# A change to a kernel

A Trainium2 kernel in raw Bass. Each change is traced through the code before it is run; then its result is given, and at the end why.

## The inputs

From the reference program:

~~~python
kernel_name = 'mk_conv_preact_d4_conv_nchw48_r2_64373b'
~~~

The reference program's inputs, by name, type and shape:

~~~text
x: float32 [4, 48, 128, 128]
L0_conv_qkv_w: float32 [144, 48, 1, 1]
L0_conv_dw_w: float32 [144, 1, 3, 3]
L0_conv_proj_w: float32 [48, 48, 1, 1]
L0_conv_temperature: float32 [1, 1, 1]
L1_conv_down_w: float32 [48, 48, 5]
L1_conv_down_b: float32 [48]
L1_conv_right_w: float32 [48, 48, 5]
L1_conv_right_b: float32 [48]
L1_conv_left_w: float32 [48, 48, 5]
L1_conv_left_b: float32 [48]
L2_conv_down_w: float32 [48, 48, 5]
L2_conv_down_b: float32 [48]
L2_conv_right_w: float32 [48, 48, 5]
L2_conv_right_b: float32 [48]
L2_conv_left_w: float32 [48, 48, 5]
L2_conv_left_b: float32 [48]
L3_conv_W1: float32 [48, 16]
L3_conv_b1: float32 [16]
L3_conv_gamma: float32 [8]
L3_conv_beta: float32 [8]
L3_conv_dw_w: float32 [8, 1, 3, 3]
L3_conv_dw_b: float32 [8]
L3_conv_pw_w: float32 [8, 8, 1, 1]
L3_conv_pw_b: float32 [8]
L3_conv_W2: float32 [8, 48]
L3_conv_b2: float32 [48]
~~~

## The kernel

This version passes the check below. Parts that the changes do not touch are left out, as marked.

~~~python
from contextlib import ExitStack
import concourse.bass as bass
from concourse import mybir
ALU = mybir.AluOpType
ACT = mybir.ActivationFunctionType
AX = mybir.AxisListType.X
F32 = mybir.dt.float32
ds = bass.ds
NB, C, H, W = 4, 48, 128, 128
HALF = 64
P = HALF + C
LO, HI = slice(0, C), slice(HALF, P)
K2, J2 = H // 2, W // 2
SUB = K2 * J2
IMG = 2 * SUB
COLS = NB * IMG
BN = 512
NSTAT = IMG // BN
GN_EPS = 1e-5
NORM_FLOOR_SQ = 1e-24
IN_ROWS = 16
IN_COLS = IN_ROWS * W
LOADS = H // IN_ROWS
BLK = 8
NBLK = K2 // BLK
# ... lines 26 to 30 left out
CHUNK = 2048
NCH = COLS // CHUNK
PER = IMG // CHUNK
VCH = 2
V_COLS = 5120
TOK = 48
HID = 16
G = HID // 2
TCOLS = H * W * C // 128
TPAIRS = TCOLS // (2 * TOK)
GROUPS = TPAIRS // 4
GW = W + 2
WQ = 16
NQ = W // WQ
LN_EPS = 1e-5
TWO = 2
# ... lines 47 to 55 stand in the diff
N_BAND = G * 3 * 5
ATT_LINKS = 8
MLP_LINKS = 10
EARLY = 10
class Chain:
    def __init__(self, eng, sem):
        self.eng, self.sem, self.links, self.turn = eng, sem, 0, None
    def enter(self, turn, rate):
        self.turn, self.rate, self.first = turn, rate, self.links
    def leave(self, turns):
        assert self.links == self.first + self.rate, (self.links - self.first, self.rate)
        self.links, self.turn = self.first + turns * self.rate, None
    def link(self, ins):
        ins.then_inc(self.sem, 1)
        self.links += 1
        self.eng.wait_ge(self.sem, self.links if self.turn is None else self.turn * self.rate + self.links)
def build(nc, x, qkv_t, v_w, dw_t, dw_v, proj_t, temp, scan_w, scan_b,
          w1, b1, gamma, beta, gdw, gdw_b, gpw_t, gpw_b, w2, b2,
          ident_c, group_half_c, group_flat_c, saved, flat, out):
    with ExitStack() as ctx:
        def sb(name, shape):
            return ctx.enter_context(nc.sbuf_tensor(name, shape, F32))
        def sem(name):
            return ctx.enter_context(nc.semaphore(name))
# ... lines 80 to 86 stand in the diff
        gn_off = sb("gn_off", [128, NB])
        gn_sq = sb("gn_sq", [128, NB])
        gn_var = sb("gn_var", [128, NB])
        gn_std = sb("gn_std", [128, NB])
        gn_scale = sb("gn_scale", [128, NB])
        gn_shift = sb("gn_shift", [128, NB])
        live_row = sb("live_row", [P, 1])
# ... lines 94 to 100 stand in the diff
        image_n = image[0:P, :].rearrange("p (g n b) -> p g b n", g=2, b=2)
        def cut(at, dims, parts=128):
            n = 1
            for m in dims:
                n *= m
            v = work[0:parts, at:at + n]
            if len(dims) == 2:
                v = v.rearrange("p (a b) -> p a b", a=dims[0])
# ... lines 109 to 115 stand in the diff
        at = 8 * ZSUB
        qkv_sb = cut(at, [3 * C], P)
        at += 3 * C
        qk_w = [cut(at + i * 6 * QK, [3, 2, QK], P) for i in range(2)]
# ... lines 120 to 134 left out
        ones = cut(at + 6 * C, [C], QK)
        at += 7 * C
        dwv_sb, temp_sb, col = cut(at, [9], C), cut(at + 9, [1], C), cut(at + 10, [8], QK)
        at += 18
        zero_row = cut(at, [J2], P)
# ... lines 140 to 173 stand in the diff
        bank_gram, bank_small, bank_wt = bank[2], bank[3], bank[4]
        bank_out = bank[5:7]
        bank_gn = bank[7]
# ... lines 177 to 179 left out
        s_gate_zero = sem("s_gate_zero")
# ... lines 181 to 187 left out
        s_stat = sem("s_stat")
        s_dve = sem("s_dve")
        s_gn_v = sem("s_gn_v")
        s_gn_mm = sem("s_gn_mm")
        s_gn_std = sem("s_gn_std")
        s_gn = sem("s_gn")
# ... lines 194 to 212 left out
        s_tail = sem("s_tail")
        s_back = [sem(f"s_back{i}") for i in range(PER)]
        s_kept_v = sem("s_kept_v")
# ... lines 216 to 223 stand in the diff
        s_xt_p = sem("s_xt_p")
        s_xt_a = sem("s_xt_a")
        s_xt_v = sem("s_xt_v")
        s_hid = sem("s_hid")
        s_gelu = sem("s_gelu")
        s_hid_t = sem("s_hid_t")
        s_hid_a = sem("s_hid_a")
        s_hid_v = sem("s_hid_v")
# ... lines 232 to 238 left out
        s_add = sem("s_add")
        s_res3 = [sem(f"s_res3_{i}") for i in range(2)]
        s_b2 = sem("s_b2")
# ... lines 242 to 250 left out
        SCANS = [(True, False, 0, False), (False, False, 0, True), (True, True, 1, False), (False, True, 2, False)]
        def line(g, along_w, at):
            return image_l[:, g, at % 2, :, at // 2, :] if along_w else image_l[:, g, at % 2, at // 2, :, :]
# ... lines 254 to 264 stand in the diff
        TAPS = [(LO, 0, 0, 1), (LO, 1, 0, 0), (HI, 0, 0, 2), (HI, 1, 0, 1), (LO, 1, 1, 2), (HI, 0, 1, 0)]
        def conv_rows(sub):
            return [(0, 1, -1), (1, 0, 0), (2, 1, 0)] if sub == 0 else [(0, 0, 0), (1, 1, 0), (2, 0, 1)]
        @block.sync
        def _(sp):
            rows = x.rearrange("b c h w -> b c (h w)")
            sp.wait_ge(s_gap, 2)
            with sp.Fori(0, NB) as b:
                with sp.Fori(0, LOADS // 2) as q:
                    for m in range(2):
                        sp.wait_ge(s_split, b * LOADS + q * 2 + m + 1)
                        src = rows[ds(b, 1), :, ds(q * 2 * IN_COLS + m * IN_COLS, IN_COLS)]
                        sp.dma_start(rows_in[m][LO, :], src.rearrange("b c n -> (b c) n")).then_inc(s_load[m], 16)
# ... lines 278 to 287 left out
            for dst, src in gate_consts:
                sp.dma_start(dst, src).then_inc(s_gate_w, 16)
            sp.wait_ge(s_scan_w, 1)
# ... lines 291 to 305 left out
            sp.wait_ge(s_x1, TWO + 2 * 2 * NBLK)
            for half, rows in enumerate((LO, HI)):
                sp.dma_start(saved[0][half, :, 0:2 * IMG], image[rows, 0:2 * IMG]).then_inc(s_save[0], 16)
            for i in range(SAVES):
                sp.wait_ge(s_x1, TWO + (NB - 1) * 2 * NBLK + (i + 1) * 2 * NBLK // SAVES)
                for half, rows in enumerate((LO, HI)):
                    dst, src = (v.rearrange("p (s n) -> p s n", s=2)[:, :, i * IMG // SAVES:(i + 1) * IMG // SAVES]
                                for v in (saved[0][half, :, 2 * IMG:], image[rows, 2 * IMG:]))
                    sp.dma_start(dst, src).then_inc(s_save[1], 16)
            sp.wait_ge(s_save[0], 32)
            sp.wait_ge(s_save[1], 32 * SAVES)
            sp.wait_ge(s_back_gap, KEPT)
            def bring(c):
                for half, rows in enumerate((LO, HI)):
                    sp.dma_start(back[c % PER][rows, :],
                                 saved[0][half, :, c * CHUNK:(c + 1) * CHUNK]).then_inc(s_back[c % PER], 16)
            def save_columns(b, c0, c1):
                for half, rows in enumerate((LO, HI)):
                    sp.dma_start(saved[1][half, :, b * IMG + c0:b * IMG + c1],
                                 image[rows, b * IMG + c0:b * IMG + c1]).then_inc(s_keep[b // 2], 16)
            for c in range(PER):
                bring(c)
            for b in range(NB - 1):
                for m in range(PER):
                    if m < VCH:
                        sp.wait_ge(s_kept_v, b * VCH + m + 1)
                    else:
                        sp.wait_ge(s_kept_p, b * (PER - VCH) + m - VCH + 1)
                    bring((b + 1) * PER + m)
                save_columns(b, 0, IMG)
            sp.wait_ge(s_kept_v, NB * VCH)
            save_columns(NB - 1, 0, VCH * CHUNK)
            sp.wait_ge(s_kept_p, NB * (PER - VCH))
            save_columns(NB - 1, VCH * CHUNK, IMG)
# ... lines 340 to 368 stand in the diff
                    sp.dma_start(grid_out[b][:, part, :],
                                 toks[:, b, :].rearrange("p (c w) -> p c w", c=C)[:, part, :]).then_inc(s_out, 16)
            sp.wait_ge(s_out, 32 * NB)
        @block.gpsimd
        def _(pool):
            pool_chain = Chain(pool, s_pool)
            def ms(v, value):
                pool_chain.link(nc.gpsimd.memset(v, value))
# ... lines 377 to 379 left out
            for m in range(2):
                nc.gpsimd.memset(rows_in[m][32:HALF, :], 0.0).then_inc(s_gap, 1)
# ... lines 382 to 400 left out
            for m in range(KEPT):
                nc.gpsimd.memset(kept[m][32:HALF, :], 0.0).then_inc(s_back_gap, 1)
            pool.wait_ge(s_back_gap, KEPT)
            pool.wait_ge(s_const, 16 * N_CONST)
            pool.wait_ge(s_gate_w, 16 * N_GATE)
            n = 0
            for c in range(G):
                for dx in range(3):
                    for dy in range(3):
                        tap = gdw_sb[:, c * 9 + dy * 3 + dx:c * 9 + dy * 3 + dx + 1]
                        if dy:
                            pool.wait_ge(s_band, n)
                            ins = nc.gpsimd.tensor_scalar(band_tmp[dy - 1], identp[:, dy:dy + 128], tap, None, ALU.mult)
                            ins.then_inc(s_band, 1)
                            pool.wait_ge(s_band, n + 1)
                            nc.gpsimd.tensor_tensor(band[:, c * 3 + dx, :], band[:, c * 3 + dx, :], band_tmp[dy - 1],
                                                    ALU.add).then_inc(s_band, 1)
                            n += 2
                        else:
                            nc.gpsimd.tensor_scalar(band[:, c * 3 + dx, :], identp[:, 0:128], tap, None,
                                                    ALU.mult).then_inc(s_band, 1)
                            n += 1
            assert n == N_BAND
            pool.wait_ge(s_band, N_BAND)
            pool.wait_ge(s_swap, 6 * K2 + 1)
            for g in range(2):
                pool.wait_ge(s_state[g], PASSES * STEPS + 1)
            with pool.Fori(0, NB) as b:
                for m in range(VCH, PER):
# ... lines 430 to 469 stand in the diff
                      (v_sb, v_w), (dwv_sb, dw_v), (proj_sb, proj_t), (temp_sb, temp.partition_broadcast(C))]
            assert len(consts) == N_CONST
            for dst, src in consts:
                act.dma_start(dst, src).then_inc(s_const, 16)
            def split(c):
                m, b, k0 = c % 2, c // LOADS, c % LOADS * BLK
                act.wait_ge(s_load[m], 32 * (c // 2 + 1))
                src = rows_in[m].rearrange("p (k s j q) -> p s k j q", k=BLK, s=2, j=J2)[:, :, :, :, 0]
# ... lines 478 to 486 stand in the diff
                    kk0, rows = 1 - sub, BLK + 1
                    top = isinstance(n, int) and n == 0 and sub == 1
                    bottom = isinstance(n, int) and n == NBLK - 1 and sub == 0
                    if top or bottom:
                        o = sub * ZSUB + (0 if top else BLK + 1) * J2
# ... lines 492 to 503 left out
            def norms(b):
                act.wait_ge(s_sm_v, 5 * b + 1)
                nc.scalar.activation(col[:, 2:3], col[:, 1:2], ACT.Sqrt).then_inc(s_sm_a, 1)
# ... lines 507 to 510 left out
            act.wait_ge(s_gn, 1)
# ... lines 512 to 519 left out
            act.wait_ge(s_gn, 2)
# ... lines 521 to 558 left out
            def normalise(layer, b, c0, c1):
                act.wait_ge(s_gn, 2 * layer + 3 + b // 2)
# ... lines 561 to 572 left out
            def exchange(along_w, i, n):
                def part(rows, s):
# ... lines 575 to 577 left out
                nc.scalar.copy(swap_tmp[HI], part(LO, 1)).then_inc(s_swap, 1)
                own_wait(act, s_swap, n + 2)
                nc.scalar.copy(part(LO, 1), part(HI, 0)).then_inc(s_swap, 1)
                own_wait(act, s_swap, n + 3)
                nc.scalar.copy(part(HI, 0), swap_tmp[HI]).then_inc(s_swap, 1)
            for layer in range(2):
# ... lines 584 to 608 left out
                with act.Fori(0, K2 - 1) as i:
                    for g in range(2):
                        own_wait(act, s_prod[g], 2 * i + (prod0 + 2))
                    exchange(True, K2 - 1 - i, 3 * i + n0)
# ... lines 613 to 631 stand in the diff
                    nc.scalar.activation(hid_t[:, i * 512:(i + 1) * 512], bank[2 + i][:, :], ACT.Gelu).then_inc(s_gelu, 1)
                act.wait_ge(s_gelu, b * 5 + 4)
                nc.scalar.activation(hid_t, hid_t, ACT.Gelu).then_inc(s_gelu, 1)
            def take_turned(b, first, dst):
                for i in range(2):
                    act.wait_ge(s_gt_p, b * 8 + (first + i))
                    nc.scalar.copy(dst[:, i * 512:(i + 1) * 512], bank[i][:, :]).then_inc(s_gt_a, 1)
            def mlp(b, more):
                for i in range(2):
                    act.wait_ge(s_hid_t, b * 4 + (i + 1))
                    nc.scalar.copy(*hidden_views(i)).then_inc(s_hid_a, 1)
                for g in range(0, 4 if more else 0, 2):
                    take_tokens(b + 1, g)
                act.wait_ge(s_ln, b * 2 + 1)
                nc.scalar.activation(s4, s3, ACT.Sqrt).then_inc(s_ln_a, 1)
                for g in range(4, EARLY if more else 0, 2):
                    take_tokens(b + 1, g)
                act.wait_ge(s_ln, b * 2 + 2)
                nc.scalar.copy(n_pad[:, :, 1:1 + W].rearrange("p c (q w) -> p q c w", q=NQ),
                               spm.rearrange("p (q c w) -> p q c w", q=NQ, c=G)).then_inc(s_ln_a, 1)
                take_turned(b, 1, n_t)
                for g in range(EARLY, GROUPS if more else 0, 2):
                    take_tokens(b + 1, g)
# ... lines 655 to 665 stand in the diff
        def _(pe):
            mm = nc.tensor.matmul
            def group_sums(r, parts, groups, c0=0, c1=NB, which=(0, 1)):
                for i in which:
                    pe.wait_ge(s_gn_v, 3 * r + 1 + i)
                    mm(bank_gn[0:parts, i * NB + c0:i * NB + c1], groups, (mean_var[:, :, 0], gn_sq[:, :])[i][0:parts, c0:c1],
                       start=True, stop=True).then_inc(s_gn_mm, 1)
            pe.wait_ge(s_const, 16 * N_CONST)
            group_sums(0, P, group_half[:, :], 0, 1)
            pe.wait_ge(s_wts, 1)
            def query_keys(stages, pairs, slots, gram_free, packed):
# ... lines 677 to 697 left out
                def gram_pair(i):
                    pe.wait_ge(s_qk_sb, pairs + (i + 1 + TWO))
# ... lines 700 to 713 left out
            def key_norms(b):
                own_wait(pe, s_sm_v, 5 * b + 2)
                mm(bank_small[0:C, 0:C], ones, gram_d[:, C:QK], start=True, stop=True).then_inc(s_sm_t, 1)
            def mixing(b):
                own_wait(pe, s_sm_v, 5 * b + 4)
                mm(bank_small[0:C, 64:64 + C], probs_n, proj_sb, start=True, stop=True).then_inc(s_sm_t, 1)
# ... lines 720 to 762 left out
            def step(layer, done, scan, n):
# ... lines 764 to 766 left out
                for g in range(2):
# ... lines 768 to 772 left out
                    mm(dst[:, 0:J2 - 1, :], wt[:, 2], src[:, 1:J2, :], start=False, stop=True).then_inc(s_prod[g], 1)
            for layer in range(2):
# ... lines 775 to 780 left out
                for scan in range(PASSES):
                    if scan == 2:
# ... lines 783 to 790 stand in the diff
                        pe.wait_ge((s_xt_a, s_xt_v)[g % 2], b * (GROUPS // 2) + g // 2)
# ... lines 792 to 798 stand in the diff
                    if after and g % 8 == 0:
                        pe.wait_ge((s_hid_a, s_hid_v)[g // 8], b * 2)
                    lanes = slice(g % 4 * 2 * HID, (g % 4 + 1) * 2 * HID)
                    last = mm(bank[2 + g // 4][lanes, :], w1_sb, x_t[g % 2][0:97, :], start=True, stop=True)
# ... lines 803 to 808 left out
            def mlp(b, more):
# ... lines 810 to 815 left out
                if more:
                    pe.wait_ge(s_xn, b + 2)
# ... lines 818 to 824 left out
                pe.wait_ge(s_add, b * 2 * NQ + TWO)
# ... lines 826 to 848 left out
                for f in range(2):
                    for q in range(NQ):
                        if q % 4 == 0 and f == 0:
                            pe.wait_ge(s_gt_a, b * 4 + (q // 4 + 3))
                        pe.wait_ge(s_add, b * 2 * NQ + (f * NQ + q + 1))
                        mm(bank[6 + q % 2][:, 0:TOK // 2 * WQ], g_t[:, q * 128:(q + 1) * 128],
                           w2_k[:, f * TOK // 2:(f + 1) * TOK // 2, :].rearrange("p a b -> p (a b)"),
                           start=True, stop=True).then_inc(s_proj, 1)
# ... lines 857 to 865 stand in the diff
            link = chain.link
            v = nc.vector
            stat6 = stats[:, :].rearrange("p (b n) -> p b n", b=NB)
            def take_stats(parts, b, c, src):
# ... lines 870 to 877 stand in the diff
                    last.then_inc(s_gn_v, 1)
                if 1 in which:
                    dve.wait_ge(s_gn_mm, 2 * r + 1)
                    link(v.tensor_copy(gn_mean[p, c], bank_gn[p, c]))
                    link(v.tensor_tensor(gn_off[p, c], mean_var[p, c, 0], gn_mean[p, c], ALU.subtract))
                    link(v.tensor_tensor(gn_sq[p, c], gn_off[p, c], gn_off[p, c], ALU.mult))
# ... lines 884 to 893 stand in the diff
                        v.tensor_scalar(gn_shift[p, c], gn_shift[p, c], one_row, None, ALU.add).then_inc(s_gn, 1)
                    else:
                        v.scalar_tensor_tensor(out=gn_shift[p, c], in0=gn_mean[p, c], scalar=-1.0, in1=gn_scale[p, c],
                                               op0=ALU.mult, op1=ALU.mult).then_inc(s_gn, 1)
                    dve.wait_ge(s_gn, r + 1)
            v.memset(bank_out[0][:, :], 0.0)
            v.memset(bank_out[1][:, :], 0.0)
            v.memset(gn_std[:, :], 1.0)
# ... lines 902 to 907 stand in the diff
                    v.tensor_tensor(qk_w[buf][rows, dy, pos, :], qkv_sb[rows, 0:QK], dw_sb[rows, dy * 3 + dx, 0:QK],
                                    ALU.mult)
            for side, dx in ((0, 0), (1, 2)):
                for dy, rows in enumerate((LO, HI)):
# ... lines 912 to 916 left out
            def x_stats(c):
                dve.wait_ge(s_split, c + 1 + TWO)
# ... lines 919 to 922 left out
                last.then_inc(s_stat, 1)
            for c in range(LOADS):
                x_stats(c)
            dve.wait_ge(s_stat, 1 + LOADS)
            group_norm(0, P, NSTAT, 0, 1)
            def take_pair(pairs, i):
                dve.wait_ge(s_qk, pairs + (i + 1 + 4))
                dve.wait_ge(s_gram, pairs + (i + 1))
                v.tensor_copy(qk_sb[i % 2], bank[i % 2][:, 0:4 * QK]).then_inc(s_qk_sb, 1)
            def softmax_step(b, t):
                if t == 0:
                    dve.wait_ge(s_gram, b * PAIRS + (PAIRS + TWO))
# ... lines 935 to 938 left out
                elif t == 1:
                    dve.wait_ge(s_sm_a, 2 * b + 1)
                    link(v.reciprocal(col[:, 3:4], col[:, 2:3]))
                    v.tensor_scalar(gram_d, ident[0:QK, 0:QK], col[:, 3:4], None, ALU.mult).then_inc(s_sm_v, 1)
                elif t == 2:
# ... lines 944 to 948 left out
                    v.tensor_scalar(col[0:C, 5:6], col[0:C, 4:5], -1.0, None, ALU.mult).then_inc(s_sm_v, 1)
                elif t == 3:
                    dve.wait_ge(s_sm_a, 2 * b + 2)
                    link(v.reciprocal(col[0:C, 7:8], col[0:C, 6:7]))
                    v.tensor_scalar(probs_n, probs, col[0:C, 7:8], None, ALU.mult).then_inc(s_sm_v, 1)
# ... lines 954 to 974 left out
            def add_block(b, n, staged, between=None):
                for sub in range(2):
# ... lines 977 to 980 left out
                    v.tensor_tensor(dst, dst, bank_out[sub][0:P, :], ALU.add).then_inc(s_x1, 1)
                    dve.wait_ge(s_x1, b * 2 * NBLK + 2 * n + (sub + 1 + TWO))
# ... lines 983 to 986 left out
            for i in range(PAIRS):
# ... lines 988 to 990 left out
                if i == PAIRS - 3:
                    dve.wait_ge(s_stat, X_STATS)
# ... lines 993 to 1003 left out
            for b in range(NB - 2):
# ... lines 1005 to 1008 left out
                add_block(b, NBLK - 1, None, lambda: pack(b * 2 * NBLK + 3 * NBLK, 0)).then_inc(s_stat, 1)
            take_all(NB - 2)
            dve.wait_ge(s_stat, X_STATS + 2)
            for n in range(NBLK):
# ... lines 1013 to 1016 left out
                if n == NBLK - 1:
                    last.then_inc(s_stat, 1)
# ... lines 1019 to 1026 left out
            last.then_inc(s_stat, 1)
            def step(layer, done, scan, n):
# ... lines 1029 to 1031 left out
                for g in range(2):
                    dve.wait_ge(s_prod[g], done + (layer * PASSES * STEPS + 1))
                    prod = bank[g][0:P, 0:2 * J2].rearrange("p (j b) -> p j b", b=2)
                    v.tensor_tensor(line(g, along_w, at), prod, line(g, along_w, src), ALU.add).then_inc(s_state[g], 1)
            for layer in range(2):
                if layer:
                    for pair in range(2):
                        for u in range(2 * pair, 2 * pair + 2):
                            for m in range(VCH):
                                dve.wait_ge(s_back[m], u * 32 + 32)
                                dst = image[0:P, u * IMG + m * CHUNK:u * IMG + (m + 1) * CHUNK]
                                v.tensor_tensor(dst, dst, back[m], ALU.add).then_inc(s_kept_v, 1)
                            for m in range(PER):
                                if m < VCH:
                                    dve.wait_ge(s_kept_v, VCH * u + (m + 1))
                                else:
                                    dve.wait_ge(s_kept_p, (PER - VCH) * u + (m - VCH + 1))
# ... lines 1049 to 1052 left out
                            last.then_inc(s_stat, 1)
                        if pair == 0:
                            dve.wait_ge(s_stat, X_STATS + NB + 2)
                            group_norm(4, P, NSTAT, 0, 2)
                dve.wait_ge(s_stat, X_STATS + (1 + layer) * NB)
# ... lines 1058 to 1065 left out
                for scan in range(PASSES):
                    for n in range(STEPS):
                        step(layer, scan * STEPS + n, scan, n)
# ... lines 1069 to 1092 stand in the diff
            dev_v = dev.rearrange("p (w f) -> p w f", f=G)
            dev2_v = dev2.rearrange("p (w f) -> p w f", f=G)
# ... lines 1095 to 1101 stand in the diff
                v.tensor_copy(x_t[1][0:96, :], bank[1][0:96, :]).then_inc(s_xt_v, 1)
            def row_norm(b, i):
                if i == 0:
# ... lines 1105 to 1112 left out
                elif i == 1:
                    link(v.tensor_tensor(dev2, dev, dev, ALU.mult))
                    link(v.tensor_reduce(s2, dev2_v, AX, ALU.add))
                    v.tensor_scalar(s3, s2, 1.0 / G, LN_EPS, ALU.mult, ALU.add).then_inc(s_ln, 1)
                elif i == 2:
                    dve.wait_ge(s_ln_a, 2 * b + 1)
                    link(v.reciprocal(s5, s4))
                    link(v.tensor_tensor(dev2_v, dev_v, s5.unsqueeze(2).to_broadcast(per_w), ALU.mult))
                elif i == 3:
                    link(v.tensor_tensor(dev2_v, dev2_v, gam_sb.unsqueeze(1).to_broadcast(per_w), ALU.mult))
                    v.tensor_tensor(spm_v.rearrange("p q c w -> p q w c"),
# ... lines 1124 to 1136 stand in the diff
                    v.tensor_tensor(chm_v[:, 4 * i:4 * i + 4],
                                    bank[i][:, :].rearrange("p (q c w) -> p q c w", q=4, c=G),
                                    pwb_sb.unsqueeze(1).unsqueeze(3).to_broadcast(q4), ALU.add).then_inc(s_pw_used, 1)
                for i in range(2):
                    c4 = [128, NQ, 4, WQ]
                    link(v.tensor_tensor(spm_v[:, :, 4 * i:4 * i + 4, :],
                                         bank[6 + i][:, :].rearrange("p (c q w) -> p q c w", c=4, q=NQ),
                                         dwb_sb[:, 4 * i:4 * i + 4].unsqueeze(1).unsqueeze(3).to_broadcast(c4),
                                         ALU.add))
                dve.wait_ge(s_pw_used, 2 * b + 2)
                link(v.tensor_tensor(chm, chm, spm, ALU.mult))
                if more:
                    take_tokens(b + 1, EARLY + 1)
                v.tensor_tensor(chm_v, chm_v, x1.rearrange("p (q w) c -> p q c w", q=NQ), ALU.mult)\
                    .then_inc(s_gate, 1)
                for g in range(EARLY + 3, GROUPS if more else 0, 2):
                    take_tokens(b + 1, g)
                if even_more:
                    affine(b + 2)
                dve.wait_ge(s_b2, b + 1)
                for f in range(2):
                    for q in range(NQ):
                        dve.wait_ge(s_proj, b * 2 * NQ + (f * NQ + q + 1))
                        dst = toks[:, ds(b, 1), :].rearrange("p b (c w) -> p (b c) w", c=C)
# ... lines 1161 to 1178 stand in the diff
    from concourse.bass_utils import run_bass_kernel_spmd as run
    nc = bacc.Bacc("TRN2", target_bir_lowering=False, num_devices=1)
# ... lines 1181 to 1208 left out
    flat = nc.dram_tensor("flat_rows", (NB, C * H * W), F32).ap()
# ... lines 1210 to 1213 left out
~~~

## The check

Each version is built for the chip and then run in the instruction-level simulator with its race detector on. The run must end, and the outputs must be finite and agree with the reference within bounds. A version can fail by a data race, a semaphore race, a deadlock, NaN or inf, wrong values, a read of memory that it has not written, or a refusal by the build. The simulator fills memory that was never written with NaN and refuses most reads of bytes that still belong to an earlier tile.

## Change 1, to the kernel above

~~~diff
--- before.py
+++ after.py
@@ -47,9 +47,11 @@
 ONE = C
 X_STATS = 1 + NB * LOADS
 SLOTS = (0, 2, 5, 8, 11, 14)
-N_CONST = 11
+N_CONST = 10
 SAVES = 4
 KEPT = 5
+WORK = 13488
+SLICE = 6
 RAW_SAVED = ((32, 32 * SAVES), (64, 96))
 N_GATE = 6 + 2 * G
 N_SCAN_DMA = 6 * 2 + 6 * 10
@@ -80,7 +82,7 @@
         image = sb("image", [128, COLS])
         identp = sb("identp", [128, 130])
         group_half = sb("group_half", [P, P])
-        group_flat = sb("group_flat", [128, 128])
+        group_tok = sb("group_tok", [P, 128])
         stats = sb("stats", [128, NB * NSTAT * 6])
         mean_var = sb("mean_var", [128, NB, 2])
         gn_mean = sb("gn_mean", [128, NB])
@@ -94,7 +96,7 @@
         scan_wt = sb("scan_wt", [P, 6, 3, P])
         band = sb("band", [128, 3 * G, 128])
         gates = sb("gates", [128, 8 * G + 9 * G])
-        work = sb("work", [128, 13300])
+        work = sb("work", [128, WORK])
         ident = identp[:, 1:129]
         one_row = ident[0:P, ONE:ONE + 1]
         image_l = image[0:P, :].rearrange("p (g s k j b) -> p g s k j b", g=2, s=2, k=K2, b=2)
@@ -109,7 +111,7 @@
             elif len(dims) == 3:
                 v = v.rearrange("p (a b c) -> p a b c", a=dims[0], b=dims[1])
             return v
-        rows_in = [band[0:P, :, :].rearrange("p a b -> p (a b)")[:, 0:IN_COLS], cut(13300 - IN_COLS, [IN_COLS], P)]
+        rows_in = [band[0:P, :, :].rearrange("p a b -> p (a b)")[:, 0:IN_COLS], cut(WORK - IN_COLS, [IN_COLS], P)]
         blk_z = [cut(i * 2 * ZSUB, [2 * ZSUB], P) for i in range(2)]
         blk_n = [cut((2 + i) * 2 * ZSUB, [2 * ZSUB], P) for i in range(2)]
         blk_2 = [r.rearrange("p (e s n) -> p e s n", e=2, s=2) for r in rows_in]
@@ -140,34 +142,36 @@
         at += J2
         qk_sb = [cut(at + i * 4 * C * 2, [4 * C * 2]) for i in range(2)]
         at += 16 * C
-        assert at <= 13300 - IN_COLS, at
-        back = [cut(i * CHUNK, [CHUNK], P) for i in range(PER)]
-        kept = back + [cut((PER + i) * CHUNK, [CHUNK], P) for i in range(KEPT - PER)]
-        nat = cut(KEPT * CHUNK, [CHUNK], P)
-        swap_tmp = cut((PER + 2) * CHUNK, [2, 64, 2], P)
-        toks = image[:, 0:NB * TCOLS].rearrange("p (b n) -> p b n", b=NB)
-        xn = image[:, NB * TCOLS:NB * TCOLS + TCOLS]
-        hid = image[:, COLS - 2048:COLS]
+        assert at <= WORK - IN_COLS, at
+        nat = cut(0, [CHUNK], P)
+        at = WORK - KEPT * CHUNK
+        kept = [cut(at + i * CHUNK, [CHUNK], P) for i in range(KEPT)]
+        back = kept[0:PER]
+        swap_tmp = cut(at - 256, [2, 64, 2], P)
+        toks = image[:, :].rearrange("p (b n) -> p b n", b=NB)[:, :, 0:TCOLS]
+        hid = image[:, TCOLS:IMG]
         x_t = [cut(i * 512, [512]) for i in range(2)]
-        at = 1024
+        n_pad = cut(1024, [G, GW])
+        at = 1024 + G * GW
         w1_sb = cut(at, [2 * HID], 97)
         at += 2 * HID
         pw_k = cut(at, [G, WQ])
         at += 128
         w2_k = cut(at, [TOK, WQ])
         at += TOK * WQ
-        n_pad = cut(at, [G, GW])
-        at += G * GW
+        assert at <= WORK - KEPT * CHUNK, at
+        at = WORK - KEPT * CHUNK
         hid_t = cut(at, [2048])
         at += 2048
         dev, dev2, n_t, g_t, chm, spm = (cut(at + i * 1024, [1024]) for i in range(6))
         at += 6 * 1024
         s1, s2, s3, s4, s5 = (cut(at + i * 128, [128]) for i in range(5))
         at += 5 * 128
-        assert at <= 13300, at
+        assert at <= WORK, at
         gdw_sb = gates[:, 0:72]
         gam_sb, bet_sb, dwb_sb, pwb_sb, pwr_sb = (gates[:, 72 + 8 * i:80 + 8 * i] for i in range(5))
         band_tmp = [sb(f"band_tmp{i}", [128, 128])[:, :] for i in range(2)]
+        pick = band_tmp[0][:, 0:WQ]
         w2r_sb = sb("w2r_sb", [128, TOK])
         b2_sb = sb("b2_sb", [128, TOK])
         bank = [ctx.enter_context(nc.psum_tensor(f"bank{i}", [128, 512], F32)) for i in range(8)]
@@ -216,8 +220,8 @@
         s_kept_p = sem("s_kept_p")
         s_x2 = [sem(f"s_x2_{i}") for i in range(KEPT)]
         s_res = sem("s_res")
-        s_nat = sem("s_nat")
-        s_flat = [sem(f"s_flat{g}") for g in range(2)]
+        s_first = [sem(f"s_first{g}") for g in range(2)]
+        s_flat = [[sem(f"s_flat{g}{i}") for i in range(2)] for g in range(2)]
         s_tok = [sem(f"s_tok{b}") for b in range(NB)]
         s_band = sem("s_band")
         s_xn = sem("s_xn")
@@ -254,11 +258,18 @@
         def step_at(forward, n):
             return (n, n + 1) if forward else (STEPS - n, STEPS - 1 - n)
         def rows_home(t):
+            if t == 0:
+                return nat.rearrange("p (b n) -> p b n", b=2)
+            g, n = (t - 1) // NBLK, (t - 1) % NBLK
+            v = image[0:P, g * 2 * IMG:(g + 1) * 2 * IMG].rearrange("p (b n) -> p b n", b=2)
+            return v[:, :, n * 2 * BN:(n + 1) * 2 * BN]
+        lines = flat.rearrange("b (c k q w) -> q b c k w", c=C, k=K2, q=2)
+        def send_rows(queue, t, parity):
             g, n = t // NBLK, t % NBLK
-            if n == 0:
-                return nat.rearrange("p (b n) -> p b n", b=2)
-            v = image[0:P, g * 2 * IMG:(g + 1) * 2 * IMG].rearrange("p (b n) -> p b n", b=2)
-            return v[:, :, (n - 1) * 2 * BN:n * 2 * BN]
+            for i in range(2):
+                queue.dma_start(lines[parity, 2 * g + i, :, n * BLK:(n + 1) * BLK, :],
+                                rows_home(t)[(LO, HI)[parity], i, :].rearrange("p (k w) -> p k w", k=BLK))\
+                    .then_inc(s_flat[g][i] if n else s_first[g], 16)
         def hidden_views(i):
             return (hid[:, i * 512:(i + 1) * 512].rearrange("p (g t c) -> p t g c", g=4, t=4),
                     bank[2 + i][:, :].rearrange("p (t g c) -> p t g c", t=4, g=4))
@@ -340,29 +351,46 @@
             sp.wait_ge(s_keep[0], 64)
             sp.wait_ge(s_keep[1], 96)
             halves = saved[1].rearrange("w c (g s n) -> c w g s n", g=2, s=2)
-            for t in range(2 * NBLK):
-                if t >= KEPT:
-                    sp.wait_ge(s_res, t - KEPT + 1)
+            def bring_kept(t):
                 g, n = t // NBLK, t % NBLK
                 for parity, rows in enumerate((LO, HI)):
                     sp.dma_start(kept[t % KEPT][rows, :].rearrange("p (w n) -> p w n", w=2),
                                  halves[:, :, g, parity, n * 2 * BN:(n + 1) * 2 * BN]).then_inc(s_x2[t % KEPT], 16)
-            for b in range(NB):
-                if b % 2 == 0:
-                    sp.wait_ge(s_nat, 64 * (b // 2 + 1))
-                    sp.wait_ge(s_flat[b // 2], 64 * (NBLK - 1))
+            def bring_tokens(b):
+                sp.wait_ge(s_stat, X_STATS + 2 * NB + 1 + b // 2)
+                sp.wait_ge(s_first[b // 2], 64)
+                sp.wait_ge(s_flat[b // 2][b % 2], 32 * (NBLK - 1))
                 sp.dma_start(toks[:, b, :], flat[b].rearrange("(p n) -> p n", p=128)).then_inc(s_tok[b], 16)
+            for t in range(KEPT):
+                bring_kept(t)
+            for t in range(NBLK):
+                sp.wait_ge(s_res, t + 1)
+                send_rows(sp, t, 0)
+                if t + KEPT < NBLK:
+                    bring_kept(t + KEPT)
+            for t in range(NBLK, NBLK + KEPT):
+                bring_kept(t)
+                if t == NBLK + 2:
+                    bring_tokens(0)
+            for t in range(NBLK, 2 * NBLK):
+                sp.wait_ge(s_res, t + 1)
+                send_rows(sp, t, 0)
+                send_rows(sp, t, 1)
+                if t + KEPT < 2 * NBLK:
+                    bring_kept(t + KEPT)
+                if t == NBLK:
+                    bring_tokens(1)
+            bring_tokens(2)
+            bring_tokens(3)
             grid = flat.rearrange("b (c h w) -> b h c w", c=C, h=H)
             grid_out = out.rearrange("b c h w -> b h c w")
             def residual(b):
-                sp.wait_ge(s_xn, b + 1)
+                sp.wait_ge(s_xt_p, (b + 1) * GROUPS)
                 sp.dma_start(toks[:, b, :].rearrange("p (c w) -> p c w", c=C), grid[b]).then_inc(s_res3[b % 2], 16)
             residual(0)
-            residual(1)
             for b in range(NB):
-                if b + 2 < NB:
-                    sp.wait_ge(s_b2, b + 1)
-                    residual(b + 2)
+                if b + 1 < NB:
+                    residual(b + 1)
                 for f in range(2):
                     sp.wait_ge(s_add, TWO + (2 * b + f + 1) * NQ)
                     part = slice(f * TOK // 2, (f + 1) * TOK // 2)
@@ -430,40 +458,42 @@
                     pool.wait_ge(s_back[m], b * 32 + 32)
                     dst = image[0:P, ds(b * IMG + m * CHUNK, CHUNK)]
                     nc.gpsimd.tensor_tensor(dst, dst, back[m], ALU.add).then_inc(s_kept_p, 1)
-            pool.wait_ge(s_res, 2 * NBLK)
-            pool.wait_ge(s_nat, 128)
             ms(w1_sb, 0.0)
-            ms(n_pad, 0.0)
-            for m in range(2):
-                nc.gpsimd.memset(x_t[m][96:128, :], 1.0).then_inc(s_gate_zero, 1)
-            pool.wait_ge(s_gate_zero, 2)
             pool.dma_start(w1_sb[0:TOK, 0:HID], w1).then_inc(s_gate_const, 16)
             pool.dma_start(w1_sb[TOK:2 * TOK, HID:2 * HID], w1).then_inc(s_gate_const, 16)
             pool.dma_start(w1_sb[96:97, 0:HID], b1).then_inc(s_gate_const, 16)
             pool.dma_start(w1_sb[96:97, HID:2 * HID], b1).then_inc(s_gate_const, 16)
             pool.wait_ge(s_band, N_BAND)
-            nc.gpsimd.tensor_copy(s1[:, 0:WQ], ident[:, 0:WQ]).then_inc(s_band, 1)
+            nc.gpsimd.tensor_copy(pick, ident[:, 0:WQ]).then_inc(s_band, 1)
             n = N_BAND + 1
             for c in range(1, G):
                 pool.wait_ge(s_band, n)
-                nc.gpsimd.tensor_tensor(s1[:, 0:WQ], s1[:, 0:WQ], ident[:, c * WQ:(c + 1) * WQ],
+                nc.gpsimd.tensor_tensor(pick, pick, ident[:, c * WQ:(c + 1) * WQ],
                                         ALU.add).then_inc(s_band, 1)
                 n += 1
             pool.wait_ge(s_band, n)
             for o in range(G):
-                nc.gpsimd.tensor_scalar(pw_k[:, o, :], s1[:, 0:WQ], pwr_sb[:, o:o + 1], None, ALU.mult)
+                nc.gpsimd.tensor_scalar(pw_k[:, o, :], pick, pwr_sb[:, o:o + 1], None, ALU.mult)
             for e in range(TOK):
-                last = nc.gpsimd.tensor_scalar(w2_k[:, e, :], s1[:, 0:WQ], w2r_sb[:, e:e + 1], None, ALU.mult)
+                last = nc.gpsimd.tensor_scalar(w2_k[:, e, :], pick, w2r_sb[:, e:e + 1], None, ALU.mult)
             last.then_inc(s_band, 1)
+            pool.wait_ge(s_first[0], 64)
+            pool.wait_ge(s_stat, X_STATS + 2 * NB + 1)
+            ms(n_pad, 0.0)
+            for m in range(2):
+                nc.gpsimd.memset(x_t[m][96:128, :], 1.0).then_inc(s_gate_zero, 1)
             with pool.Fori(0, NB // 2) as t:
                 for m in range(2):
                     pool.wait_ge(s_res3[m], 16 * t + 16)
                     v = toks[:, ds(2 * t + m, 1), :].rearrange("p b (c w) -> p (b c) w", c=C)
-                    nc.gpsimd.tensor_tensor(v, v, b2_sb[:, :].unsqueeze(2).to_broadcast([128, C, W]),
-                                            ALU.add).then_inc(s_b2, 1)
+                    for c in range(0, C, SLICE):
+                        last = nc.gpsimd.tensor_tensor(v[:, c:c + SLICE, :], v[:, c:c + SLICE, :],
+                                                       b2_sb[:, c:c + SLICE].unsqueeze(2).to_broadcast([128, SLICE, W]),
+                                                       ALU.add)
+                    last.then_inc(s_b2, 1)
         @block.scalar
         def _(act):
-            consts = [(identp[:, :], ident_c), (group_half[:, :], group_half_c), (group_flat[:, :], group_flat_c),
+            consts = [(identp[:, :], ident_c), (group_half[:, :], group_half_c),
                       (qkv_sb[LO, :], qkv_t), (qkv_sb[HI, :], qkv_t),
                       (dw_sb[LO].rearrange("p a b -> p (a b)"), dw_t.partition_broadcast(C)),
                       (dw_sb[HI].rearrange("p a b -> p (a b)"), dw_t.partition_broadcast(C)),
@@ -478,9 +508,9 @@
                 nc.scalar.copy(image_l[:, b // 2, :, k0:k0 + BLK, :, b % 2], src).then_inc(s_split, 1)
             for c in range(LOADS):
                 split(c)
-            def deviation(r, c0=0, c1=NB):
+            def deviation(r, c0=0, c1=NB, parts=128):
                 act.wait_ge(s_gn_v, 3 * r + 3)
-                nc.scalar.activation(gn_std[:, c0:c1], gn_var[:, c0:c1], ACT.Sqrt).then_inc(s_gn_std, 1)
+                nc.scalar.activation(gn_std[0:parts, c0:c1], gn_var[0:parts, c0:c1], ACT.Sqrt).then_inc(s_gn_std, 1)
             deviation(0, 0, 1)
             def stage(b, n, m):
                 for sub in range(2):
@@ -613,19 +643,13 @@
                 for g in range(2):
                     act.wait_ge(s_state[g], (layer + 1) * (PASSES * STEPS + 1))
                 exchange(True, 0, n0 + 3 * (K2 - 1))
-            lines = flat.rearrange("b (c k q w) -> q b c k w", c=C, k=K2, q=2)
-            for t in range(2 * NBLK):
-                g, n = t // NBLK, t % NBLK
+            for t in range(NBLK):
                 act.wait_ge(s_res, t + 1)
-                for parity, part in enumerate((LO, HI)):
-                    for i in range(2):
-                        act.dma_start(lines[parity, 2 * g + i, :, n * BLK:(n + 1) * BLK, :],
-                                      rows_home(t)[part, i, :].rearrange("p (k w) -> p k w", k=BLK))\
-                            .then_inc(s_flat[g] if n else s_nat, 16)
-            deviation(6)
+                send_rows(act, t, 1)
+            deviation(6, 0, 2, 128)
             def take_tokens(b, g):
                 act.wait_ge(s_xt_p, b * GROUPS + (g + 1))
-                nc.scalar.copy(x_t[0][0:96, :], bank[0][0:96, :]).then_inc(s_xt_a, 1)
+                nc.scalar.copy(x_t[g % 2][0:96, :], bank[g % 2][0:96, :]).then_inc((s_xt_a, s_xt_v)[g % 2], 1)
             def gelu_twice(b):
                 for i in range(4):
                     act.wait_ge(s_hid, b * GROUPS + 4 * (i + 1))
@@ -655,11 +679,16 @@
                 take_turned(b, 7, g_t)
                 if more:
                     gelu_twice(b + 1)
-            for g in range(0, GROUPS, 2):
+            for g in range(GROUPS):
                 take_tokens(0, g)
             act.wait_ge(s_gate_zero, 2)
+            act.wait_ge(s_res, 2 * NBLK)
             gelu_twice(0)
-            with act.Fori(0, NB - 1) as b:
+            act.wait_ge(s_first[1], 64)
+            act.wait_ge(s_xn, 2)
+            mlp(0, True)
+            deviation(7, 2, NB, 128)
+            with act.Fori(1, NB - 1) as b:
                 mlp(b, True)
             mlp(NB - 1, False)
         @block.tensor
@@ -783,8 +812,16 @@
                         pe.wait_ge(s_swap, (2 * layer + 1) * 3 * K2 + 1)
                     for n in range(STEPS):
                         step(layer, scan * STEPS + n, scan, n)
-            group_sums(6, 128, group_flat[:, :])
+            def token_sums(r, c0, c1):
+                pe.wait_ge(s_gn_v, 3 * r + 1)
+                mm(bank_gn[0:P, c0:c1], group_half[:, :], mean_var[0:P, c0:c1, 0], start=True, stop=True)
+                mm(bank_gn[:, 2 * NB + c0:2 * NB + c1], group_tok[:, :], mean_var[0:P, c0:c1, 0],
+                   start=True, stop=True).then_inc(s_gn_mm, 1)
+                pe.wait_ge(s_gn_v, 3 * r + 2)
+                mm(bank_gn[:, NB + c0:NB + c1], group_tok[:, :], gn_sq[0:P, c0:c1], start=True, stop=True).then_inc(s_gn_mm, 1)
+            token_sums(6, 0, 2)
             pe.wait_ge(s_gate_const, 16 * 4)
+            pe.wait_ge(s_gate_zero, 2)
             def tokens(b, g0, g1, after=True):
                 def turn_tokens(g):
                     if g >= 2:
@@ -792,7 +829,7 @@
                     for t in range(4):
                         o = (4 * g + t) * 2 * TOK
                         last = nc.tensor.transpose(bank[g % 2][0:2 * TOK, t * 128:(t + 1) * 128],
-                                                   xn[:, o:o + 2 * TOK], ident)
+                                                   toks[:, b, o:o + 2 * TOK], ident)
                     last.then_inc(s_xt_p, 1)
                 def hidden(g):
                     pe.wait_ge((s_xt_a, s_xt_v)[g % 2], b * (GROUPS // 2) + (g // 2 + 1))
@@ -857,9 +894,11 @@
             pe.wait_ge(s_xn, 1)
             tokens(0, 0, GROUPS, False)
             pe.wait_ge(s_band, N_BAND + G + 1)
-            with pe.Fori(0, NB - 1) as b:
-                mlp(b, True)
-            mlp(NB - 1, False)
+            mlp(0, True)
+            pe.wait_ge(s_add, 2 * NQ + TWO)
+            token_sums(7, 2, NB)
+            for b in range(1, NB):
+                mlp(b, b + 1 < NB)
         @block.vector
         def _(dve):
             chain = Chain(dve, s_dve)
@@ -870,8 +909,9 @@
                 dst = stat6[0:parts, ds(b, 1), ds(c * 6, 6)].rearrange("p b n -> p (b n)")
                 return v.bn_stats(dst, src)
             def group_norm(r, parts, n_stat, c0=0, c1=NB, which=(0, 1, 2)):
-                with_ones = 2 <= r < 6
+                with_ones, to_tokens = 2 <= r < 6, r >= 6
                 p, c = slice(0, parts), slice(c0, c1)
+                q = slice(0, 128) if to_tokens else p
                 if 0 in which:
                     for b in range(c0, c1):
                         last = v.bn_aggr(mean_var[p, b, :], stat6[p, b, 0:6 * n_stat])
@@ -884,10 +924,13 @@
                     v.tensor_tensor(gn_sq[p, c], gn_sq[p, c], mean_var[p, c, 1], ALU.add).then_inc(s_gn_v, 1)
                 if 2 in which:
                     dve.wait_ge(s_gn_mm, 2 * r + 2)
-                    v.tensor_scalar(gn_var[p, c], bank_gn[p, NB + c0:NB + c1], GN_EPS, None, ALU.add).then_inc(s_gn_v, 1)
+                    v.tensor_scalar(gn_var[q, c], bank_gn[q, NB + c0:NB + c1], GN_EPS, None, ALU.add).then_inc(s_gn_v, 1)
                     dve.wait_ge(s_gn_std, r + 1)
-                    link(v.reciprocal(gn_scale[p, c], gn_std[p, c]))
-                    if with_ones:
+                    link(v.reciprocal(gn_scale[q, c], gn_std[q, c]))
+                    if to_tokens:
+                        v.scalar_tensor_tensor(out=gn_shift[:, c], in0=bank_gn[:, 2 * NB + c0:2 * NB + c1], scalar=-1.0,
+                                               in1=gn_scale[:, c], op0=ALU.mult, op1=ALU.mult).then_inc(s_gn, 1)
+                    elif with_ones:
                         link(v.tensor_scalar(gn_scale[p, c], gn_scale[p, c], live_row[:, :], None, ALU.mult))
                         link(v.scalar_tensor_tensor(out=gn_shift[p, c], in0=gn_mean[p, c], scalar=-1.0,
                                                     in1=gn_scale[p, c], op0=ALU.mult, op1=ALU.mult))
@@ -902,6 +945,8 @@
             v.memset(gn_var[:, :], 1.0).then_inc(s_stat, 1)
             dve.wait_ge(s_const, 16 * N_CONST)
             link(v.tensor_scalar(live_row[:, :], one_row, -1.0, 1.0, ALU.mult, ALU.add))
+            v.tensor_copy(group_tok[:, :].rearrange("p (g n) -> p g n", n=8),
+                          group_half[:, 0:C].rearrange("p (g n) -> p g n", n=3)[:, :, 0:1].to_broadcast([P, 16, 8]))
             dve.wait_ge(s_zero, 1)
             for rows, pos, buf, dx in TAPS:
                 for dy in range(3):
@@ -1069,24 +1114,32 @@
                 dve.wait_ge(s_swap, (6 + layer * 3) * K2 + 1)
                 for g in range(2):
                     dve.wait_ge(s_state[g], (layer + 1) * (PASSES * STEPS + 1))
-            for t in range(2 * NBLK):
+            def relayout(t):
                 g, n = t // NBLK, t % NBLK
                 dve.wait_ge(s_x2[t % KEPT], 32 * (t // KEPT + 1))
                 if t:
                     dve.wait_ge(s_res, t)
-                if t == NBLK:
-                    dve.wait_ge(s_nat, 64)
                 state = image[0:P, g * 2 * IMG:(g + 1) * 2 * IMG].rearrange("p (w n) -> p w n", w=2)
-                state = state[:, :, n * 2 * BN:(n + 1) * 2 * BN].rearrange("p w (n b) -> p w n b", b=2)
-                v.tensor_tensor(rows_home(t).rearrange("p b (n w) -> p w n b", w=2), state,
-                                kept[t % KEPT].rearrange("p (w n b) -> p w n b", w=2, b=2), ALU.add).then_inc(s_res, 1)
-            for b in range(NB):
-                dve.wait_ge(s_tok[b], 16)
-                for c in range(TCOLS // BN):
-                    last = take_stats(128, b, c, toks[:, b, c * BN:(c + 1) * BN])
-            last.then_inc(s_stat, 1)
+                state = state[:, :, n * 2 * BN:(n + 1) * 2 * BN].rearrange("p w (n b) -> p b w n", b=2)
+                o = rows_home(t).rearrange("p b (n w) -> p b w n", w=2)
+                x2 = kept[t % KEPT].rearrange("p (w n b) -> p b w n", w=2, b=2)
+                for i in range(2):
+                    last = v.tensor_tensor(o[:, i], state[:, i], x2[:, i], ALU.add)
+                last.then_inc(s_res, 1)
+            def rows_stats(t):
+                g, n = t // NBLK, t % NBLK
+                dve.wait_ge(s_res, t + 1)
+                for i in range(2):
+                    for h in range(2):
+                        last = take_stats(P, 2 * g + i, 2 * n + h, rows_home(t)[:, i, h * BN:(h + 1) * BN])
+                if n == NBLK - 1:
+                    last.then_inc(s_stat, 1)
+            for t in range(NBLK):
+                relayout(t)
+            for t in range(NBLK):
+                rows_stats(t)
             dve.wait_ge(s_stat, X_STATS + 2 * NB + 1)
-            group_norm(6, 128, TCOLS // BN)
+            group_norm(6, P, NSTAT, 0, 2)
             per_w = [128, W, G]
             x1 = hid.rearrange("p (w f) -> p w f", f=HID)[:, :, 0:G]
             x2 = hid.rearrange("p (w f) -> p w f", f=HID)[:, :, G:HID]
@@ -1095,7 +1148,8 @@
             chm_v = chm.rearrange("p (q c w) -> p q c w", q=NQ, c=G)
             spm_v = spm.rearrange("p (q c w) -> p q c w", q=NQ, c=G)
             def affine(b):
-                v.tensor_scalar(xn, toks[:, ds(b, 1), :].rearrange("p b n -> p (b n)"), gn_scale[:, ds(b, 1)],
+                xn = toks[:, ds(b, 1), :].rearrange("p b n -> p (b n)")
+                v.tensor_scalar(xn, xn, gn_scale[:, ds(b, 1)],
                                 gn_shift[:, ds(b, 1)], ALU.mult, ALU.add).then_inc(s_xn, 1)
             def take_tokens(b, g):
                 dve.wait_ge(s_xt_p, b * GROUPS + (g + 1))
@@ -1124,13 +1178,17 @@
                                     dev2.rearrange("p (q w f) -> p q w f", q=NQ, f=G),
                                     bet_sb.unsqueeze(1).unsqueeze(1).to_broadcast([128, NQ, WQ, G]),
                                     ALU.add).then_inc(s_ln, 1)
-            def mlp(b, more, even_more):
+            def mlp(b, more, even_more, behind=None):
                 for i in range(4):
                     row_norm(b, i)
+                    if behind and i < 2:
+                        behind(NBLK + 3 + i)
                     if more:
                         take_tokens(b + 1, 2 * i + 1)
                 for g in range(9, EARLY if more else 0, 2):
                     take_tokens(b + 1, g)
+                for t in range(5, NBLK if behind else 0):
+                    behind(NBLK + t)
                 dve.wait_ge(s_gt_p, 8 * b + 6)
                 for i in range(2):
                     q4 = [128, 4, G, WQ]
@@ -1161,18 +1219,27 @@
                         dst = dst[:, f * TOK // 2:(f + 1) * TOK // 2, q * WQ:(q + 1) * WQ]
                         v.tensor_tensor(dst, dst, bank[6 + q % 2][:, 0:TOK // 2 * WQ].rearrange("p (c w) -> p c w", w=WQ),
                                         ALU.add).then_inc(s_add, 1)
+            relayout(NBLK)
+            relayout(NBLK + 1)
+            dve.wait_ge(s_tok[0], 16)
             affine(0)
+            for t in range(NBLK + 2, 2 * NBLK):
+                relayout(t)
+            for t in range(3):
+                rows_stats(NBLK + t)
+            dve.wait_ge(s_tok[1], 16)
+            affine(1)
             dve.wait_ge(s_gate_zero, 2)
             dve.wait_ge(s_gate_w, 16 * N_GATE)
-            for g in range(1, GROUPS, 2):
-                take_tokens(0, g)
-            affine(1)
-            with dve.Fori(0, NB - 2) as b:
-                chain.enter(b, MLP_LINKS)
-                mlp(b, True, True)
-                chain.leave(NB - 2)
-            mlp(NB - 2, True, False)
-            mlp(NB - 1, False, False)
+            dve.wait_ge(s_first[1], 64)
+            mlp(0, True, False, rows_stats)
+            dve.wait_ge(s_stat, X_STATS + 2 * NB + 2)
+            group_norm(7, P, NSTAT, 2, NB)
+            for b in range(2, NB):
+                dve.wait_ge(s_tok[b], 16)
+            affine(2)
+            for b in range(1, NB):
+                mlp(b, b + 1 < NB, b + 2 < NB)
 def kernel(**inputs):
     import numpy as np
     import concourse.bacc as bacc
~~~

### Trace

1. The hunks in order.
 - Constants: N_CONST 10, WORK 13488, SLICE 6.
 - `group_flat` becomes `group_tok`, [112,128]. `work` grows by 188 columns.
 - `rows_in[1]` moves to 11440.
 - `nat` moves to 0, `kept`/`back` to 3248, `swap_tmp` to 2992. `toks` gets stride IMG, `hid` becomes image columns 6144:8192, and `pick` lies in `band_tmp[0]`.
 - `s_nat` goes; `s_first[2]` and `s_flat[2][2]` come.
 - `rows_home` and `send_rows` are rewritten.
 - SP interleaves kept loads, row sends and token loads; `residual` waits on `s_xt_p`.
 - Pool drops the `s_res`/`s_nat` waits, memsets `n_pad` and `x_t` later, and slices the b2 add.
 - ACT sends only 8 blocks, takes both token parities for image 0, and peels mlp(0).
 - PE gets `token_sums` and peeled loops.
 - DVE splits `relayout`, computes statistics on rows, normalises in two halves and applies `affine` in place.

2. Constants: IMG=8192, TCOLS=6144, NBLK=8, GROUPS=16, NQ=8, NSTAT=16. The `consts` list now has identp, group_half, two qkv, two dw, v, dwv, proj and temp, so 10 entries, which matches N_CONST.

3. Space per partition in bytes: image 131072, work 53952, band 12288, scan_wt 8064, stats 1536, band_tmp 1024, gates 544, identp 520, group_tok 512, group_half 448, w2r and b2 384, small ones about 150. The sum is about 210.5 thousand. The Trainium skill's SBUF page gives about 208 KiB usable, 212992. The growth is 752 bytes, so it fits.

4. Does anything in `work` overlap while live?
 - x_t is 0..1024, n_pad 1024..2064, w1_sb 2064..2096, pw_k to 2224, w2_k to 2992, swap_tmp 2992..3248, kept 3248..13488.
 - nat is 0..2048, so of these it shares bytes only with x_t and n_pad.
 - Pool writes w1_sb, pw_k and w2_k early, all above 2048 and below swap_tmp.
 - For n_pad and x_t, Pool waits `s_first[0]` at 64 (two images, two parities, 16 each) and `s_stat` X_STATS+2*NB+1. Those cover the sends of nat and `rows_stats(0)`. PE waits `s_gate_zero` 2 before any transpose, so ACT's x_t copies follow too.

5. kept[4] is now 11440..13488, exactly `rows_in[1]`, which the old kept did not touch. Its gap memset is guarded in lines 382 to 400, which are left out. The old kept[0] to kept[2] already covered blk_z and the odd blk_n of the last conv block, and band (`rows_in[0]`) is written right after. A guard good for those should cover this, but the printed lines do not prove it.

6. `hid_t` and dev..s5 occupy 3248..12080, inside kept. ACT waits `s_res` 2*NBLK before `gelu_twice(0)`, and DVE enters mlp(0) after relayout(15). All kept reads are then over.

7. Does relayout overwrite unread state?
 - Home(t) for t=1 is group 0, block 0, read by relayout(0). For t=7 it is block 6. For t=8 it is group 0, block 7, read by relayout(7). For t=9 it is group 1, block 0.
 - `dve.wait_ge(s_res, t)` orders each. Within one t, half 0 writes block n-1 and half 1 reads block n, which are disjoint.

8. Kept slots. SP brings 0..4; after s_res 1, 2, 3 it brings 5, 6, 7 into slots 0, 1, 2. After s_res 8 it brings 8..12 into slots 3, 4, 0, 1, 2, whose readers were 3..7. Then 13 follows s_res 9, 14 follows 10 and 15 follows 11. relayout(13) waits s_x2[3] at 96, from loads 3, 8 and 13. The count agrees.

9. Token load 0 writes image 0 columns 0..6144, homes 1..6. Its waits are statistics of group 0, `s_first[0]` 64, and `s_flat[0][0]` 32*7=224, the exact total of seven n by two parities. Since every wait is for a full total, the mixed ACT and SP increments do no harm. Loads 2 and 3 wait for the second `s_stat` step, made by rows_stats(15). DVE issues that in mlp(0) before `s_gt_p` and before `s_b2`, so SP's later `residual(0)` is not needed first. No cycle arises.

10. `hid` covers home(7) and home(8) of image 0. ACT writes it in mlp(0) after `s_first[1]` 64, the sends of home(8), and `s_xn` 2. affine(1) follows `s_tok[0]`, hence the sends of home(7), and follows rows_stats(8). Both old contents are finished.

11. Statistics: indices 2n+h run 0..15 for each image. Blocks 8, 9, 10 are done before mlp(0), 11 and 12 via i=0 and 1, then 13, 14, 15. A channel group of 3*16384 elements is 8 flat partitions of 6144, so repeating column 3g of group_half eight times is the right map. group_tok is written by DVE long before its first `s_gn_v` increment for r=6.

12. PSUM bank 7. The third matmul's start=True clears bits in the bank before DVE reads columns 2NB+. The Trainium skill's PSUM page says that only bits are cleared and the data stays readable. Nothing accumulates there. The third matmul waits 3r+2, after DVE's gn_mean read. For r=7, PE waits s_add 18, the whole of mlp(0). PE's mlp(1) waits `s_xn` 3, which affine(2) gives after group_norm(7). The scalar_tensor_tensor has one PSUM and one SBUF input, which is legal.

13. Semaphore `s_xt_v` is incremented by ACT 8 times for image 0, then by DVE. DVE's first take waits s_xt_p 18, which PE reaches after waiting on the eighth ACT increment. The two sources are ordered.

14. `p b n -> p (b n)` on toks now merges a size-1 dimension of stride 8192 with n=6144. `take_stats` does the same merge with stride 96 and n=6 in the unchanged lines, so the view builds.

15. residual(b) overwrites toks[b] after s_xt_p (b+1)*16, the last transpose reading it. For b=1, 32 is met inside PE's mlp(0); for b=3, 64 inside mlp(2). DVE's `s_b2` b+1 is then reachable. affine(2) follows group_norm(7), and affine(3) falls in mlp(1), after `s_tok[3]`. ACT's deviation(7) comes before its mlp(1), matching DVE and PE.

16. The slices of the b2 add cover 8*6=48 channels, and each Q7 core stays on its own partitions. The increment on the last slice covers the earlier ones.

17. No printed line yields a fault. The riskiest new access is `hid` over the tail of image 0, closed by `act.wait_ge(s_xn, 2)` with `act.wait_ge(s_first[1], 64)`. What remains open is the unseen guard of kept[4]. The forecast is a pass.

Verdict before the run: it passes the check (chance of passing: 80 in 100).

### Result

The version failed with a data race.

~~~text
RaceCondition: Single-core race (core 0)
WRITE(image) without proper synchronization with prior op READ(image) which is DVE instruction #3039, but this WRITE is only synchronized with DVE instructions through #3038.
Prior Instruction I-20247 : DVE BNStats wait:S[s_res]>=9 out=[dt.float32@stats_set+192:[[384, 112], [1, 6]]] in=[dt.float32@image_set+7168:[[32768, 112], [1, 512]]] 
Current Instruction I-20267 : DVE TensorCopy wait:S[s_hid_t]>=3 out=[dt.float32@image_set+7168:[[32768, 128], [32, 4], [128, 4], [1, 32]]] in=[dt.float32@bank4_set:[[512, 128], [1, 512]]]  update:S[s_hid_v]++1
~~~

## Trying a fix

Both instructions are on DVE. The read #3039, on image columns 7168 to 7679 with `s_res` 9 and stats offset 192 = 2*96, is the first `bn_stats` of `rows_stats(8)` over home(8). The write is the copy into `hid` quarter 2, 6144 + 2*512 = 7168, likely issued in the left-out part of `row_norm(0, 0)`. Its wait on `s_hid_t` reaches back, through PE and ACT's `act.wait_ge(s_res, 2 * NBLK)`, only to `relayout(15)`, evidently #3038. The new `hid = image[:, TCOLS:IMG]` makes them overlap. ACT waits `s_xn` 2; DVE does not. A repair can make DVE wait for an increment behind `rows_stats(8)`: `affine(1)` raises `s_xn` to 2. One wait before `mlp(0, ...)` also covers quarter 3.

~~~diff
--- before.py
+++ after.py
@@ -1233,4 +1233,5 @@
             dve.wait_ge(s_gate_w, 16 * N_GATE)
             dve.wait_ge(s_first[1], 64)
+            dve.wait_ge(s_xn, 2)
             mlp(0, True, False, rows_stats)
             dve.wait_ge(s_stat, X_STATS + 2 * NB + 2)
~~~

`affine(1)` comes after all reads of `rows_stats(8)` to `rows_stats(10)`, so waiting for its increment orders them before both DVE quarters of `hid`. The value 2 is reached by DVE's own earlier instructions, and `affine(2)` comes much later, so neither a deadlock nor a miscount is added. No space changes. The remaining risk is a second fault further into `mlp(0)`, the second normalisation in bank 7 or the residual loads, none of which the failing run finished. Chance of passing: 82 in 100.

The patched version passed the check.

The run confirms that this one wait closes the race, and no second fault showed in the simulator; the patched version was not run on a chip. The patch cures the fault for the check and keeps the whole change. DVE now waits for `affine(1)` to finish before it enters mlp(0). Directly behind `affine(1)` would also do. The copy's place in `row_norm(0, 0)` was a guess at left-out lines, and was marked as likely.

## Why change 1 failed

The checker's message gives the rule: on DVE, program order alone does not count, and a completion that covers the read must reach the writer. Before the change `hid` was `image[:, COLS - 2048:COLS]`, outside the `toks` that the statistics read, and `s_stat` was waited after them.

The Trainium skill's PSUM page calls the VectorE queue strict FIFO, and the statistics stand before the copy in that queue.

On a chip. Only the checker objects to this; by the code and the pages no harm to the result on a chip follows (not run).

The trace in hindsight. Step 10 went wrong. It says "ACT writes it in mlp(0)" and closes with `s_first[1]` and `s_xn` 2. ACT loops `for i in range(2)` over `hidden_views(i)`, which is columns 6144 to 7167 only, the home of block 7. The other half falls to DVE, as `(s_hid_a, s_hid_v)[g // 8]` suggests and the message's `s_hid_v` shows. ACT's `act.wait_ge(s_xn, 2)` also stands after `gelu_twice(0)`, so the gelu and `s_hid_t` need not carry it to DVE. Listing DVE's waits between `rows_stats(NBLK + t)` and mlp(0) would have shown none on its own later increments: `s_tok[1]`, `s_gate_zero`, `s_gate_w` and `s_first[1]` are raised by DMAs and Pool memsets, and none of those waits for the statistics of blocks 8 to 10.

Step 17 repeated the same closure for its riskiest access. Step 6 rested on DVE issue order for `dev` over `kept`. A better ground is the `s_res` 15 wait in relayout(15), since `dev` onward touches only slots 1 to 4, and relayout(15) reads slot 0.

To carry over. When a buffer is moved onto bytes that the same engine read earlier, find every engine that writes it, and for each one a wait that reaches back, directly or through other engines' waits and increments, to an increment on a compute instruction of the reading engine, or to an explicit drain of it, issued at or after the last read; on the reading engine itself an explicit drain serves too, without a wait. Under this race detector, program order on the Vector engine does not close that gap.
